# A change to a kernel

A Trainium2 kernel in Tile. Each change is traced through the code before it is run; then its result is given, and at the end why.

## The inputs

The reference program's inputs, by name, type and shape:

~~~text
x: float32 [8, 512, 256]
ctx_768: float32 [8, 64, 192]
mask_BxS2_bk0: bool [8, 64]
mask_BxS_bf1: bool [8, 512]
mask_BxS2_bf1: bool [8, 64]
L0_xattn_W_q: float32 [256, 512]
L0_xattn_W_k: float32 [192, 512]
L0_xattn_W_v: float32 [192, 512]
L0_xattn_W_o: float32 [512, 256]
L0_xattn_b_o: float32 [256]
L0_ffn_expert_sel: float32 [16, 256]
L0_ffn_keys: float32 [16, 256, 64]
L0_ffn_values: float32 [16, 64, 256]
L0_ffn_route_scale: float32 [1]
L1_xattn_Wq: float32 [256, 128]
L1_xattn_Wk: float32 [192, 128]
L1_xattn_Wv: float32 [192, 256]
L1_xattn_W_film_in: float32 [256, 512]
L1_xattn_b_film_in: float32 [512]
L1_xattn_W_film_out: float32 [256, 512]
L1_xattn_b_film_out: float32 [512]
L1_xattn_g_norm_in: float32 [256]
L1_xattn_b_norm_in: float32 [256]
L1_xattn_g_norm_out: float32 [256]
L1_xattn_b_norm_out: float32 [256]
L1_xattn_g_ffn: float32 [256]
L1_xattn_b_ffn: float32 [256]
L1_xattn_W1: float32 [256, 1024]
L1_xattn_b1: float32 [1024]
L1_xattn_W2: float32 [1024, 256]
L1_xattn_b2: float32 [256]
L1_xattn_log_dt: float32 [256]
L1_xattn_A_re: float32 [256, 64]
L1_xattn_A_im: float32 [256, 64]
L1_xattn_C_re: float32 [256, 64]
L1_xattn_C_im: float32 [256, 64]
L1_xattn_D_skip: float32 [256]
L1_xattn_mod_gate: float32 []
L1_ffn_gate_w: float32 [8, 256]
L1_ffn_ln_gamma: float32 [256]
L1_ffn_ln_beta: float32 [256]
L1_ffn_fc1s: float32 [8, 1024, 256]
L1_ffn_b1s: float32 [8, 1024]
L1_ffn_fc2s: float32 [8, 256, 1024]
L1_ffn_b2s: float32 [8, 256]
~~~

## The kernel

This version passes the check below. Parts that the changes do not touch are left out, as marked.

~~~python
import math
from types import SimpleNamespace
from contextlib import ExitStack
import concourse.bass as bass
import concourse.tile as tile
from concourse import mybir
from concourse._compat import with_exitstack
from concourse.masks import make_identity
F32 = mybir.dt.float32
I32 = mybir.dt.int32
U8 = mybir.dt.uint8
F16 = mybir.dt.float16
BF16 = mybir.dt.bfloat16
AF = mybir.ActivationFunctionType
ALU = mybir.AluOpType
AX = mybir.AxisListType
PSUM = bass.MemoryType.PSUM
DRAM = bass.MemoryType.DRAM
P = 128
B, S, D = 8, 512, 256
NT = B * S
TPB = S // P
NTILE = NT // P
SC, DC = 64, 192
H0, H1 = 8, 4
NE0, NE1 = 16, 8
FF = 1024
NF = FF // P
NSTATE = 64
KTOP0 = 4
KTOP1 = 32
CAP = NT // NE1
NQ = CAP // P
ROW = D + NE1
EPS = 1e-5
FMAX = 3.4028234663852886e38
PAD = -1e30
OUT_OF_LIST = 1024.0
TOK_SHIFT = 2048.0
IN_TIME = (0, 1, 3, 2)
SEARCH_ROUNDS = 13
ROUND = 12582912.0
INV2PI = 1.0 / (2.0 * math.pi)
PI_A = 6.28125
PI_B = 2.0 * math.pi - PI_A
SIN_MAX = 3.1415925
LN2_A = 0.693359375
LN2_B = math.log(2.0) - LN2_A
@with_exitstack
def xattn_ffn_two_layers(ctx: ExitStack, tc: tile.TileContext, a: dict, out: bass.AP):
    nc = tc.nc
    def pool(stack, name, bufs=1, **kw):
        return stack.enter_context(tc.tile_pool(name=name, bufs=bufs, **kw))
    const = pool(ctx, "const")
    pt = pool(ctx, "pt", 2, space=PSUM)
    pm = pool(ctx, "pm", 4, space=PSUM)
    po = pool(ctx, "po", 2, space=PSUM)
    small = pool(ctx, "small", 4)
    dram = pool(ctx, "dram", 1, space=DRAM)
    def ps_t():
        return pt.tile([P, 512], F32, name="ps_t")
    def ps_m():
        return pm.tile([P, 512], F32, name="ps_m")
    def ps_o():
        return po.tile([P, 512], F32, name="ps_o")
    def load(p, name, src, shape, dtype=F32, eng=None):
        t = p.tile(shape, dtype, name=name)
        (eng or nc.sync).dma_start(t, src)
        return t
    def spread_row(p, name, src, eng=None):
        return load(p, name, src.partition_broadcast(P), [P, src.shape[0]], F32, eng)
    def bcast(ap, shape):
        return ap.to_broadcast(shape)
    def tiles(b):
        return slice(b * TPB, (b + 1) * TPB)
    xr = a["x"].rearrange("(t p) d -> p t d", p=P)
    outr = out.rearrange("(t p) d -> p t d", p=P)
    mid_x = dram.tile([NT, D], F32, name="mid_x")
    midr = mid_x.rearrange("(t p) d -> p t d", p=P)
    tab = dram.tile([NT, ROW], F32, name="tab")
    tabr = tab.rearrange("(t p) d -> p t d", p=P)
    ident = const.tile([P, P], F32, name="ident")
    make_identity(nc, ident)
    ident_h = const.tile([P, P], BF16, name="ident_h")
    nc.vector.tensor_copy(ident_h, ident)
    mhalf = const.tile([P, 1], F32, name="mhalf")
    nc.gpsimd.memset(mhalf, -0.5)
    Kf = const.tile([P, 12, D], F32, name="Kf")
    scores = const.tile([P, NTILE, NE1], F32, name="scores")
    def key_bias(p, src, name):
        m8 = p.tile([P, B * SC], U8, name=name + "_u8")
        nc.scalar.dma_start(m8, src.partition_broadcast(P))
        mb = p.tile([P, B * SC], F32, name=name)
        nc.vector.tensor_scalar(mb, m8, 1.0, FMAX, ALU.subtract, ALU.mult)
        return mb
    def inv_sqrt(dst, var):
        nc.gpsimd.tensor_scalar(dst, var, EPS, None, ALU.add)
        nc.gpsimd.tensor_tensor(dst, dst, bcast(mhalf, dst.shape), ALU.pow)
    class Norm:
        def __init__(self, name, twice=False):
            self.mv = const.tile([P, NTILE, 2], F32, name="mv_" + name)
            self.rs = const.tile([P, NTILE], F32, name="rs_" + name)
            self.nm = const.tile([P, NTILE], F32, name="nm_" + name)
            self.r2 = const.tile([P, NTILE], F32, name="r2_" + name) if twice else None
        def rows(self, src, t):
            st = small.tile([P, 6], F32, name="bnst")
            nc.vector.bn_stats(st, src)
            nc.vector.bn_aggr(self.mv[:, t, :], st)
        def close(self, b):
            sl = tiles(b)
            inv_sqrt(self.rs[:, sl], self.mv[:, sl, 1])
            nc.vector.scalar_tensor_tensor(
                self.nm[:, sl], self.mv[:, sl, 0], -1.0, self.rs[:, sl], ALU.mult, ALU.mult
            )
            if self.r2 is not None:
                r2 = self.r2[:, sl]
                nc.gpsimd.tensor_tensor(r2, self.rs[:, sl], self.rs[:, sl], ALU.mult)
                nc.gpsimd.tensor_tensor(r2, r2, self.mv[:, sl, 1], ALU.mult)
                inv_sqrt(r2, r2)
        def apply(self, dst, src, t):
            nc.scalar.activation(
                dst, src, AF.Identity, bias=self.nm[:, t : t + 1], scale=self.rs[:, t : t + 1]
            )
    n_a0, n_f0, n_f1, n_out = Norm("a0"), Norm("f0"), Norm("f1"), Norm("out")
    n_a1, n_z = Norm("a1", True), Norm("z", True)
    def transposed(p, rows, name, evict=None):
# ... lines 127 to 131 left out
        dst = p.tile([P, D // P, S], F32, name=name)
# ... lines 133 to 138 left out
    def mm(ps, pairs):
        n = len(pairs)
        for i, (lhsT, rhs) in enumerate(pairs):
            nc.tensor.matmul(ps, lhsT, rhs, start=(i == 0), stop=(i == n - 1))
    def emit(parts):
        due = []
        for i, (g, n, t0, t1) in enumerate(parts):
            due += [(t0 + (t1 - t0) * (k + 0.5) / n, i) for k in range(n)]
        for _, i in sorted(due):
            next(parts[i][0], None)
        for p in parts:
            assert next(p[0], "done") == "done", p
    def two_layers(first, rhs):
        acc = [ps_o() for _ in range(TPB // 2)]
        for f in range(NF):
            h = first(f)
            yield
            for j in range(TPB):
                nc.tensor.matmul(
# ... lines 158 to 162 left out
                )
            yield
        return [v.rearrange("p (i d) -> p i d", i=2) for v in acc]
    eb = pool(ctx, "early_b")
    kblk = eb.tile([P, B, H1, SC], F32, name="kblk")
    nc.gpsimd.memset(kblk, 0.0)
    V1T = eb.tile([P, 2, B * SC], F32, name="V1T")
    sr, sl = ExitStack(), ExitStack()
    fw = pool(sr, "f0_c", side="right")
    xa = pool(sr, "xa", 3, side="right")
    f0t = pool(sr, "f0_t", 2, side="right")
    xs = {}
    def load_x(b):
        xs[b] = xa.tile([P, TPB, D], F32, name="xa")
        nc.sync.dma_start(xs[b], xr[:, tiles(b), :])
    load_x(0)
    cw = pool(sl, "a0_c")
    M0 = cw.tile([P, 2, B, H0, SC], F32, name="M0")
    VO = cw.tile([P, B, H0 // 2, D], F32, name="VO")
    with ExitStack() as s0:
# ... lines 183 to 198 left out
        kT = wp.tile([P, 4, B * SC], F32, name="kT")
        vT = wp.tile([P, 4, B * SC], F32, name="vT")
# ... lines 201 to 211 left out
        for b in range(B):
            for hp in range(2):
                ps = ps_m()
                for g in range(2):
                    for r0 in (0, 64):
                        c = 2 * hp + g
                        mm(
                            ps[r0 : r0 + 64, g * D : (g + 1) * D],
                            [(vT[r0 : r0 + 64, c, b * SC : (b + 1) * SC], wo[r0 : r0 + 64, c, :])],
                        )
                nc.vector.tensor_copy(VO[:, b, 2 * hp : 2 * hp + 2, :], ps.rearrange("p (g d) -> p g d", g=2))
        ps = ps_m()
        mm(ps, [(wk1[:, c, :], ctxT[:, c, :]) for c in range(2)])
        for h in range(H1):
            r = slice(32 * h, 32 * h + 32)
            nc.scalar.copy(kblk[r, :, h, :], ps[r].rearrange("p (b j) -> p b j", b=B))
        for m in range(2):
            ps = ps_m()
            mm(ps, [(wv1[:, c, m * P : (m + 1) * P], ctxT[:, c, :]) for c in range(2)])
            nc.scalar.copy(V1T[:, m, :], ps)
    spread = fw.tile([3 * NE0, NF, P], BF16, name="spread")
    with ExitStack() as st:
        sp_i = pool(st, "f0_i").tile([3 * NE0, FF], I32, name="sp_i")
        nc.gpsimd.iota(sp_i, [[1, NE0], [0, 64]], base=3 * NE0, channel_multiplier=-1)
        nc.vector.tensor_scalar(sp_i, sp_i, NE0 - 1, None, ALU.bitwise_and)
        nc.vector.tensor_scalar(spread.rearrange("p f n -> p (f n)"), sp_i, 0.0, None, ALU.is_equal)
    def conv_kernel(stack):
        kg = pool(stack, "kg")
        shp = [P, D]
        dskip = kg.tile([1, D], F32, name="dskip")
        Kt = kg.tile([P, TPB, D], F32, name="Kt")
        jv = kg.tile([P, 32], F32, name="jv")
        hv = kg.tile([P, 16], F32, name="hv")
        ph = kg.tile([P, 1], F32, name="ph")
        av = kg.tile(shp, F32, name="av")
        bv = kg.tile(shp, F32, name="bv")
        uc = kg.tile(shp, F32, name="uc")
        us = kg.tile(shp, F32, name="us")
        U = kg.tile([P, D // 2, 16], F32, name="U")
        kts = []
        def tt(o, i0, i1, op, eng=nc.vector):
            eng.tensor_tensor(o, i0, i1, op)
        def ts(o, i0, s1, s2, op0, op1=ALU.bypass, eng=nc.vector):
            eng.tensor_scalar(o, i0, s1, s2, op0, op1)
        def reduced(k, w):
            ts(k, w, INV2PI, ROUND, ALU.mult, ALU.add)
            ts(k, k, ROUND, None, ALU.subtract)
            nc.vector.scalar_tensor_tensor(w, k, -PI_A, w, ALU.mult, ALU.add)
            nc.vector.scalar_tensor_tensor(w, k, -PI_B, w, ALU.mult, ALU.add)
            ts(w, w, SIN_MAX, -SIN_MAX, ALU.min, ALU.max)
        def params():
            nc.sync.dma_start(dskip, a["D_skip"].rearrange("(o d) -> o d", o=1))
            nc.gpsimd.iota(jv, [[1, 32]], base=0, channel_multiplier=0, allow_small_or_imprecise_dtypes=True)
            nc.gpsimd.iota(hv, [[32, 16]], base=0, channel_multiplier=0, allow_small_or_imprecise_dtypes=True)
            nc.gpsimd.memset(ph[0:64], math.pi / 2)
            nc.gpsimd.memset(ph[64:128], 0.0)
            with ExitStack() as sp:
                params_in(pool(sp, "kp"))
            kts.append(pool(stack, "kt"))
        def params_in(kp):
            ldt = spread_row(kp, "ldt", a["log_dt"])
            are = load(kp, "are", a["A_re"], shp)
            aim = load(kp, "aim", a["A_im"], shp)
            cre = load(kp, "cre", a["C_re"], shp)
            cim = load(kp, "cim", a["C_im"], shp)
            k, r, p, dt, den, t2 = (kp.tile(shp, F32, name="kp_%d" % i) for i in range(6))
            ki = kp.tile(shp, I32, name="kp_i")
            ts(k, ldt, 1.0 / math.log(2.0), ROUND, ALU.mult, ALU.add)
            ts(k, k, ROUND, None, ALU.subtract)
            ts(k, k, -126.0, 127.0, ALU.max, ALU.min)
            nc.vector.scalar_tensor_tensor(r, k, -LN2_A, ldt, ALU.mult, ALU.add)
            nc.vector.scalar_tensor_tensor(r, k, -LN2_B, r, ALU.mult, ALU.add)
            ts(p, r, 1.0 / 8.0, 1.0, ALU.mult, ALU.add)
            for n in range(7, 0, -1):
                tt(p, p, r, ALU.mult)
                ts(p, p, 1.0 / n, 1.0, ALU.mult, ALU.add)
            ts(ki, k, 127.0, 8388608.0, ALU.add, ALU.mult)
            tt(dt, p, ki.bitcast(F32), ALU.mult)
            tt(av, dt, are, ALU.mult)
            tt(bv, dt, aim, ALU.mult)
            em1, wb, wh = k, r, p
            nc.scalar.activation(em1, av, AF.Tanh, scale=0.5)
            ts(den, em1, -1.0, 1.0, ALU.mult, ALU.add)
            nc.vector.reciprocal(den, den)
            tt(em1, em1, den, ALU.mult)
            ts(em1, em1, 2.0, None, ALU.mult)
            ts(wb, bv, 1.0, None, ALU.mult)
            ts(wh, bv, 0.5, None, ALU.mult)
            reduced(ldt, wb)
            reduced(t2, wh)
            nc.scalar.activation(wb, wb, AF.Sin)
            nc.scalar.activation(wh, wh, AF.Sin)
            q, er, ei = dt, wh, wb
            tt(q, wh, wh, ALU.mult)
            ts(q, q, 2.0, None, ALU.mult)
            ts(er, q, -1.0, 1.0, ALU.mult, ALU.add)
            tt(er, er, em1, ALU.mult)
            tt(er, er, q, ALU.subtract)
            nc.vector.scalar_tensor_tensor(ei, em1, 1.0, wb, ALU.add, ALU.mult)
            nr, ni, t1 = dt, ldt, k
            tt(nr, cre, er, ALU.mult)
            tt(t1, cim, ei, ALU.mult)
            tt(nr, nr, t1, ALU.subtract)
            tt(ni, cre, ei, ALU.mult)
            tt(t1, cim, er, ALU.mult)
            tt(ni, ni, t1, ALU.add)
            tt(t1, are, are, ALU.mult)
            tt(t2, aim, aim, ALU.mult)
            tt(t1, t1, t2, ALU.add)
            nc.vector.reciprocal(den, t1)
            dcr, dci = cre, cim
            tt(dcr, nr, are, ALU.mult)
            tt(t1, ni, aim, ALU.mult)
            tt(dcr, dcr, t1, ALU.add)
            tt(dcr, dcr, den, ALU.mult)
            tt(dci, ni, are, ALU.mult)
            tt(t1, nr, aim, ALU.mult)
            tt(dci, dci, t1, ALU.subtract)
            tt(dci, dci, den, ALU.mult)
            ts(uc[0:64], dcr[0:64], 2.0, None, ALU.mult)
            ts(us[0:64], dci[0:64], -2.0, None, ALU.mult)
            ts(uc[64:128], dci[64:128], -2.0, None, ALU.mult)
            ts(us[64:128], dcr[64:128], -2.0, None, ALU.mult)
        def u_part(c):
            n = 64
            d0 = c * n
            shape = [P, n, 16]
            dsl = slice(d0, d0 + n)
            def per_d(v):
                return bcast(v[:, dsl].unsqueeze(2), shape)
            hb = bcast(hv.unsqueeze(1), shape)
            e = kts[0].tile(shape, F32, name="k_e")
            w = kts[0].tile(shape, F32, name="k_w")
            cs = kts[0].tile(shape, F32, name="k_c")
            tt(e, per_d(av), hb, ALU.mult)
            tt(w, per_d(bv), hb, ALU.mult)
            nc.scalar.activation(e, e, AF.Exp)
            reduced(kts[0].tile(shape, F32, name="k_k"), w)
            nc.scalar.activation(cs, w, AF.Sin, scale=0.5)
            nc.scalar.activation(w, w, AF.Sin)
            tt(cs, cs, cs, ALU.mult)
            ts(cs, cs, -2.0, 1.0, ALU.mult, ALU.add)
            tt(cs, cs, per_d(uc), ALU.mult)
            tt(w, w, per_d(us), ALU.mult)
            tt(cs, cs, w, ALU.add)
            tt(U[:, d0 % (D // 2) : d0 % (D // 2) + n, :], cs, e, ALU.mult)
        def v_part(c):
            n = 32
            d0 = c * n
            shape = [P, n, 32]
            dsl = slice(d0, d0 + n)
            def per_d(v):
                return bcast(v[:, dsl].unsqueeze(2), shape)
            jb = bcast(jv.unsqueeze(1), shape)
            e = kts[0].tile(shape, F32, name="k_e")
            w = kts[0].tile(shape, F32, name="k_w")
            tt(e, per_d(av), jb, ALU.mult)
            tt(w, per_d(bv), jb, ALU.mult)
            ts(w, w, ph, None, ALU.add)
            nc.scalar.activation(e, e, AF.Exp)
            reduced(kts[0].tile(shape, F32, name="k_k"), w)
            nc.scalar.activation(w, w, AF.Sin)
            tt(e, e, w, ALU.mult)
            ps = ps_m()
            for d in range(n):
                mm(ps[0:32, d * 16 : (d + 1) * 16], [(e[:, d, :], U[:, (d0 + d) % (D // 2), :])])
            src = ps[0:32, :].rearrange("p (d a q) -> p q a d", d=32, q=4)
            for q in range(4):
                nc.vector.tensor_copy(Kt[q * 32 : (q + 1) * 32, :, d0 : d0 + n], src[:, q, :, :])
        def transform():
            FW = []
            for j, name in enumerate(("k_e", "k_w", "k_c", "k_k")):
                FW.append(kts[0].tile([P, 1024], F32, name=name))
                nc.sync.dma_start(FW[-1], a["FW"].rearrange("(j p) k -> p j k", p=P)[:, j, :])
            tt(Kt[0:1, 0, :], Kt[0:1, 0, :], dskip, ALU.add)
            for f in range(8):
                ps = ps_m()
                mm(ps[:, :D], [(FW[j][:, f * P : (f + 1) * P], Kt[:, j, :]) for j in range(TPB)])
                nc.scalar.copy(Kf[:, f, :], ps[:, :D])
            nc.vector.tensor_copy(Kf[:, 8:12, :], Kf[:, 0:4, :])
            nc.vector.tensor_copy(Kf[0:1, 8, :], Kf[0:1, 4, :])
            nc.vector.memset(Kf[0:1, 4, :], 0.0)
        steps = [params]
        for half in range(2):
            steps += [lambda c=c: u_part(c) for c in (2 * half, 2 * half + 1)]
            steps += [lambda c=c: v_part(c) for c in range(4 * half, 4 * half + 4)]
        return steps + [transform]
    a0t = pool(sl, "a0_t", 2)
    def attend0(b):
        xb = xs[b]
        for j in range(TPB):
            n_a0.rows(xb[:, j, :], b * TPB + j)
        n_a0.close(b)
        def rows(j):
            xn = a0t.tile([P, D], F32, name="xn")
            n_a0.apply(xn, xb[:, j, :], b * TPB + j)
            nc.gpsimd.tensor_tensor(xb[:, j, :], xb[:, j, :], bo, ALU.add)
            return xn
        yield
        xnT = transposed(a0t, rows, "xnT")
        yield
        def weights(j):
            ps = ps_m()
            mm(
                ps,
                [
                    (xnT[:, k, j * P : (j + 1) * P], M0[:, k, b, :, :].rearrange("p h j -> p (h j)"))
                    for k in range(2)
                ],
            )
            sc = a0t.tile([P, H0, SC], F32, name="sc", bufs=3)
            nc.vector.scalar_tensor_tensor(
                sc,
                ps.rearrange("p (h j) -> p h j", h=H0),
                0.125,
                bcast(mb0[:, b * SC : (b + 1) * SC].unsqueeze(1), [P, H0, SC]),
                ALU.mult,
                ALU.add,
            )
            mx = small.tile([P, H0], F32, name="mx0")
            nc.vector.tensor_reduce(mx, sc, AX.X, ALU.max)
            nc.vector.tensor_tensor(sc, sc, bcast(mx.unsqueeze(2), [P, H0, SC]), ALU.subtract)
            nc.scalar.activation(sc, sc, AF.Exp)
            sm = small.tile([P, H0], F32, name="sm0")
            nc.vector.tensor_reduce(sm, sc, AX.X, ALU.add)
            nc.vector.reciprocal(sm, sm)
            nc.gpsimd.tensor_tensor(sc, sc, bcast(sm.unsqueeze(2), [P, H0, SC]), ALU.mult)
            return sc
        def values(j, sc):
            pe = ps_t()
            scf = sc.rearrange("p h j -> p (h j)")
            for q in range(4):
                nc.tensor.transpose(pe[:, q * P : (q + 1) * P], scf[:, q * P : (q + 1) * P], ident)
            eT = a0t.tile([P, 4, P], F32, name="eT")
            nc.scalar.copy(eT.rearrange("p q t -> p (q t)"), pe)
            ps = ps_m()
            mm(ps[:, :D], [(eT[:, q, :], VO[:, b, q, :]) for q in range(4)])
            nc.vector.tensor_tensor(xb[:, j, :], ps[:, :D], xb[:, j, :], ALU.add)
            n_f0.rows(xb[:, j, :], b * TPB + j)
        scs = {}
        for j in range(TPB + 1):
            if j < TPB:
                scs[j] = weights(j)
                yield
            if j > 0:
                values(j - 1, scs.pop(j - 1))
                yield
        n_f0.close(b)
    routed = {}
    def route0(b):
        xb = xs[b]
        def rows(j):
            xn = f0t.tile([P, D], F32, name="xn")
            n_f0.apply(xn, xb[:, j, :], b * TPB + j)
            return xn
        xnT = transposed(f0t, rows, "xnT")
        yield
        psr = ps_m()
        for j in range(TPB):
# ... lines 471 to 474 left out
        NP = NE0 + 8 - KTOP0
        lg = f0t.tile([P, TPB, NP], F32, name="lg")
        nc.gpsimd.memset(lg[:, :, NE0:NP], PAD)
        nc.vector.tensor_copy(lg[:, :, 0:NE0], psr[:, : TPB * NE0].rearrange("p (j e) -> p j e", j=TPB))
        w = f0t.tile([P, TPB, NE0], F32, name="w")
        nc.scalar.activation(w, lg[:, :, 0:NE0], AF.Sigmoid)
        m8 = f0t.tile([P, TPB, 8], F32, name="m8")
        wrk = f0t.tile([P, TPB, NP], F32, name="wrk")
        for j in range(TPB):
            nc.vector.max(m8[:, j, :], lg[:, j, :])
        nc.vector.memset(m8[:, :, KTOP0:8], PAD)
        for j in range(TPB):
            nc.vector.match_replace(wrk[:, j, :], m8[:, j, :], lg[:, j, :], 2.0 * PAD)
        sel = f0t.tile([P, TPB, NE0], F32, name="sel")
        nc.vector.tensor_tensor(sel, wrk[:, :, 0:NE0], lg[:, :, 0:NE0], ALU.not_equal)
        nc.vector.tensor_tensor(w, w, sel, ALU.mult)
        sm = small.tile([P, TPB], F32, name="sm1")
        nc.vector.tensor_reduce(sm, w, AX.X, ALU.add)
        nc.vector.tensor_scalar(sm, sm, 1e-9, None, ALU.max)
        nc.vector.reciprocal(sm, sm)
        nc.vector.tensor_tensor(w, w, bcast(sm.unsqueeze(2), [P, TPB, NE0]), ALU.mult)
        nc.vector.tensor_scalar(w, w, rsc, None, ALU.mult)
        w3 = f0t.tile([P, TPB, 3, NE0], BF16, name="w3")
        for i in range(3):
            nc.vector.tensor_copy(w3[:, :, i, :], w)
            if i < 2:
                nc.vector.tensor_tensor(w, w, w3[:, :, i, :], ALU.subtract)
        yield
        pw = pt.tile([P, 1024], BF16, name="ps_t")
        for j in range(TPB):
            nc.tensor.transpose(
                pw[: 3 * NE0, j * P : (j + 1) * P], w3[:, j].rearrange("p i e -> p (i e)"), ident_h
            )
        wT = f0t.tile([3 * NE0, S], BF16, name="wT")
        nc.scalar.copy(wT, pw[: 3 * NE0, :S])
        routed[b] = xnT, wT
    def experts0(b):
        xb = xs[b]
        xnT, wT = routed.pop(b)
        def first(f):
            ps = ps_m()
            mm(ps, [(keys[:, k, f * P : (f + 1) * P], xnT[:, k, :]) for k in range(2)])
            wB = ps_m()
            mm(wB, [(spread[:, f, :], wT)])
            h = f0t.tile([P, S], F32, name="hT", bufs=4)
            nc.scalar.activation(h, ps, AF.Relu)
            nc.vector.tensor_tensor(h, h, wB, ALU.mult)
            return h
        for i, acc in enumerate((yield from two_layers(first, vals))):
            pair = xb[:, 2 * i : 2 * i + 2, :]
            nc.vector.tensor_tensor(pair, acc, pair, ALU.add)
            for j in (2 * i, 2 * i + 1):
                n_a1.rows(xb[:, j, :], b * TPB + j)
        n_a1.close(b)
        nc.sync.dma_start(midr[:, tiles(b), :], xb)
    steps = conv_kernel(sl)
    def build():
        for step in steps:
            step()
            yield
    def staged(b):
        load_x(b)
        yield
    ns = SimpleNamespace()
    s2l, s2r, sx = ExitStack(), ExitStack(), ExitStack()
    def convolving():
        sl.close()
        ns.xb_p = pool(sx, "xb", 4)
        ns.xi_p = pool(sx, "xi", 4)
        a1c = ns.a1c = pool(s2l, "a1_c")
        ns.wq1 = load(a1c, "wq1", a["Wq1"].rearrange("(k p) n -> p k n", p=P), [P, 2, P])
        gate = ns.gate = spread_row(a1c, "gate", a["mod_gate"])
        ns.mb1 = key_bias(a1c, a["mask2"], "mb1")
        tm8 = load(a1c, "tm8", a["tmask"], [P, NTILE], U8)
        ns.tm = a1c.tile([P, NTILE], F32, name="tm")
        nc.vector.tensor_scalar(ns.tm, tm8, 1.0 / H1, None, ALU.mult)
        with ExitStack() as st:
            tmp = pool(st, "a1_w")
            gb = [spread_row(tmp, n, a[n]) for n in ("g_in", "b_in")]
            ns.films = {
                "in": film_weights(tmp, "W_fi", "b_fi", "Fin", gb),
                "out": film_weights(tmp, "W_fo", "b_fo", "Fout"),
            }
        ns.FX = load(a1c, "FX", a["FX"].rearrange("(j p) k -> p j k", p=P), [P, 2, 1024])
        ns.a1t = pool(s2l, "a1_t", 2)
        ns.cvt = pool(s2l, "cv_t", 2)
    def dense():
        sr.close()
        late = pool(s2r, "late", side="right")
        ns.IW = load(late, "IW", a["IW"].rearrange("(f p) t -> p f t", p=P), [P, 8, 2 * P])
        ns.w1 = load(late, "w1", a["W1"].rearrange("(k p) n -> p k n", p=P), [P, 2, FF])
        ns.w2 = load(late, "w2", a["W2"].rearrange("(c p) n -> p c n", p=P), [P, NF, D])
        ns.gff = load(late, "gff", a["g_ffn"], [P, 2])
        ns.bff = load(late, "bff", a["b_ffn"], [P, 2])
        ns.b1 = load(late, "b1", a["b1"], [P, NF])
        ns.b2 = spread_row(late, "b2", a["b2"])
        ns.gout = spread_row(late, "gout", a["g_out"])
        ns.bout = spread_row(late, "bout", a["b_out"])
        ns.gwT = load(late, "gwT", a["gwT"].rearrange("(k p) n -> p k n", p=P), [P, 2, NE1])
        ns.f1t = pool(s2r, "f1_t", 2, side="right")
        ns.zt_p = pool(s2r, "z_t", side="right")
    def film_weights(tmp, wname, bname, name, gb=None):
        w = load(ns.a1c, name + "_w", a[wname].rearrange("(k p) n -> p k n", p=P), [P, 2, 2 * D])
        brow = ns.a1c.tile([65, 2 * D], F32, name=name + "_b")
        nc.sync.dma_start(brow[64:65, :], a[bname].rearrange("(o d) -> o d", o=1))
        nc.vector.tensor_scalar(brow[64:65, :], brow[64:65, :], ns.gate[64:65, :], None, ALU.mult)
        nc.vector.tensor_scalar(brow[64:65, :D], brow[64:65, :D], 1.0, None, ALU.add)
        nc.vector.tensor_scalar(w, w, ns.gate, None, ALU.mult)
        if gb is not None:
            for rows, v in ((slice(0, P), w), (slice(64, 65), brow[64:65].unsqueeze(1))):
                n = rows.stop - rows.start
                s, h = v[:, :, :D], v[:, :, D:]
                g, b_ = (bcast(t[rows].unsqueeze(1), [n, v.shape[1], D]) for t in gb)
                t = tmp.tile([P, 2, D], F32, name=name + "_t")[rows, : v.shape[1]]
                nc.vector.tensor_tensor(t, s, b_, ALU.mult)
# ... lines 590 to 592 left out
    def film(which, b):
        w, brow = ns.films[which]
        ps = ps_m()
        mm(ps[0:SC, :], [(V1T[:, k, b * SC : (b + 1) * SC], w[:, k, :]) for k in range(2)])
        F = ns.a1t.tile([65, 2 * D], F32, name="F" + which, bufs=1)
        nc.scalar.copy(F[0:SC, :], ps[0:SC, :])
        nc.gpsimd.tensor_copy(F[64:65, :], brow[64:65, :])
        return F
    xbs, xis, ams = {}, {}, {}
    def attend1(b):
        xb = xbs[b] = ns.xb_p.tile([P, TPB, D], F32, name="xb")
        nc.sync.dma_start(xb, midr[:, tiles(b), :])
        xi = xis[b] = ns.xi_p.tile([P, TPB, D], F32, name="xi")
        def rows(j):
            n_a1.apply(xi[:, j, :], xb[:, j, :], b * TPB + j)
            return xi[:, j, :]
# ... lines 609 to 611 left out
        qT = ns.a1t.tile([P, S], F32, name="qT")
        nc.scalar.copy(qT, psq)
        yield
        am = ns.a1t.tile([P, TPB, SC], F32, name="am")
        scs = []
        for j in range(TPB):
# ... lines 618 to 622 left out
            sc = ns.a1t.tile([P, H1, SC], F32, name="sc1", bufs=5)
# ... lines 624 to 631 left out
            scs.append(sc)
        yield
        for j in range(TPB):
            t = b * TPB + j
            sc = scs[j]
            wrk = ns.a1t.tile([P, H1, SC], F32, name="wrk1", bufs=3)
            top = ns.a1t.tile([P, H1, KTOP1], F32, name="top", bufs=3)
            sm = small.tile([P, H1], F32, name="sm2")
            nmx = small.tile([P, H1], F32, name="nmx")
            for i in range(0, KTOP1, 8):
# ... lines 642 to 646 left out
                if i == 0:
                    nc.vector.tensor_scalar(nmx, top[:, :, 0], -1.0, None, ALU.mult)
                yield
            nc.vector.tensor_tensor(wrk, wrk, sc, ALU.not_equal)
            for h in range(H1):
# ... lines 652 to 659 left out
            nc.vector.tensor_reduce(am[:, j, :], sc.rearrange("p h j -> p j h"), AX.X, ALU.add)
        yield
        Fin = film("in", b)
        pa = ps_t()
        for j in range(TPB):
            nc.tensor.transpose(pa[0:SC, j * P : (j + 1) * P], am[:, j, :], ident)
        amT = ams[b] = ns.a1t.tile([65, S], F32, name="amT")
# ... lines 667 to 677 left out
    def convolve(b):
        xb, xi, amT = xbs[b], xis[b], ams.pop(b)
        Fout = film("out", b)
        fold = [ns.cvt.tile([P, 2, D], F32, name="fold%d" % i, bufs=1) for i in range(2)]
        nc.vector.tensor_tensor(fold[0], xi[:, 0:2, :], xi[:, 2:4, :], ALU.add)
        nc.gpsimd.tensor_tensor(fold[1], xi[:, 0:2, :], xi[:, 2:4, :], ALU.subtract)
        yield
        yf = [None] * 8
        for f in range(4):
            ps = ps_m()
            for c in range(2):
                mm(
                    ps[:, c * D : (c + 1) * D],
                    [
                        (ns.FX[:, h, (4 * c + f) * P : (4 * c + f + 1) * P], fold[(c + f // 2) % 2][:, h, :])
                        for h in range(2)
                    ],
                )
            xf = ps.rearrange("p (c d) -> p c d", c=2)
            for o, (kk, op) in enumerate(((Kf8, ALU.subtract), (KfX, ALU.add))):
                t = ns.cvt.tile([P, 2, D], F32, name="t%d" % o)
                nc.vector.tensor_tensor(t, xf, kk[:, f], ALU.mult)
                y = ns.cvt.tile([P, D], F32, name="yf", bufs=10)
                nc.gpsimd.tensor_tensor(y, t[:, 0, :], t[:, 1, :], op)
                yf[4 * o + f] = y
            yield
        for h in range(2):
            ps = ps_m()
            for i, part in enumerate(((0, 1, 6, 7), (4, 5, 2, 3))):
                mm(ps[:, i * D : (i + 1) * D], [(ns.IW[:, f, h * P : (h + 1) * P], yf[f]) for f in part])
            yield
            even = ns.cvt.tile([P, D], F32, name="even")
            nc.scalar.copy(even, ps[:, :D])
            for j, op in ((h, ALU.add), (h + 2, ALU.subtract)):
                t = b * TPB + j
                yv = ns.cvt.tile([P, D], F32, name="yv")
                nc.vector.tensor_tensor(yv, even, ps[:, D:], op)
                u = ns.cvt.tile([P, D], F32, name="u")
                n_a1.apply(u, xb[:, j, :], t)
                psf = ps_m()
                mm(psf, [(amT[:, j * P : (j + 1) * P], Fout)])
                nc.vector.tensor_tensor(yv, yv, psf[:, :D], ALU.mult)
                nc.vector.tensor_tensor(yv, yv, psf[:, D:], ALU.add)
                nc.gpsimd.tensor_tensor(xi[:, j, :], yv, u, ALU.add)
                n_f1.rows(xi[:, j, :], t)
                yield
        n_f1.close(b)
    def dense1(b):
        xi = xis[b]
        def rows(j):
            hn = ns.f1t.tile([P, D], F32, name="hn")
            n_f1.apply(hn, xi[:, j, :], b * TPB + j)
            nc.gpsimd.tensor_tensor(xi[:, j, :], xi[:, j, :], ns.b2, ALU.add)
            return hn
        def affine(dst, src, k):
            nc.scalar.activation(dst, src, AF.Identity, bias=ns.bff[:, k : k + 1], scale=ns.gff[:, k : k + 1])
        hT = transposed(ns.f1t, rows, "hT1", affine)
        yield
        def first(f):
            ps = ps_m()
            mm(ps, [(ns.w1[:, k, f * P : (f + 1) * P], hT[:, k, :]) for k in range(2)])
            g = ns.f1t.tile([P, S], F32, name="gT", bufs=4)
            nc.scalar.activation(g, ps, AF.Gelu, bias=ns.b1[:, f : f + 1])
            return g
        for i, acc in enumerate((yield from two_layers(first, ns.w2))):
            pair = xi[:, 2 * i : 2 * i + 2, :]
            nc.vector.tensor_tensor(pair, acc, pair, ALU.add)
            for j in (2 * i, 2 * i + 1):
                n_out.rows(xi[:, j, :], b * TPB + j)
        n_out.close(b)
    def settle(b):
        xb, xi = xbs[b], xis[b]
        for j in range(TPB):
            t = b * TPB + j
            r = ns.zt_p.tile([P, D], F32, name="r_out", bufs=2)
            n_out.apply(r, xi[:, j, :], t)
            nc.gpsimd.tensor_tensor(r, r, ns.gout, ALU.mult)
            nc.gpsimd.tensor_tensor(r, r, ns.bout, ALU.add)
            nc.vector.tensor_tensor(xb[:, j, :], xb[:, j, :], r, ALU.add)
            n_z.rows(xb[:, j, :], t)
            yield
        n_z.close(b)
        z = zs[b] = ns.zt_p.tile([P, TPB, D], F32, name="z")
        for j in range(TPB):
            n_z.apply(z[:, j, :], xb[:, j, :], b * TPB + j)
            nc.gpsimd.tensor_tensor(xb[:, j, :], xb[:, j, :], z[:, j, :], ALU.add)
    zs = {}
    def offer(b):
        xis.pop(b)
        xb, z = xbs.pop(b), zs.pop(b)
        zT = transposed(ns.zt_p, lambda j: z[:, j, :], "zT")
        yield
        zt = ns.zt_p.tile([P, TPB, ROW], F32, name="zt")
        for j in range(TPB):
            t = b * TPB + j
            nc.scalar.activation(zt[:, j, :D], z[:, j, :], AF.Identity, scale=n_z.r2[:, t : t + 1])
        ps = ps_m()
        for i, j in enumerate(IN_TIME):
            mm(
                ps[:, i * NE1 : (i + 1) * NE1],
                [(zT[:, k, j * P : (j + 1) * P], ns.gwT[:, k, :]) for k in range(2)],
            )
        sl = tiles(b)
        nc.scalar.activation(scores[:, sl, :], ps[:, : TPB * NE1].rearrange("p (j e) -> p j e", j=TPB), AF.Tanh)
        nc.vector.tensor_scalar(scores[:, sl, :], scores[:, sl, :], 1.0, 0.5, ALU.add, ALU.mult)
        nc.sync.dma_start(outr[:, sl, :], xb)
        nc.gpsimd.tensor_copy(zt[:, 0:2, D:], scores[:, b * TPB : b * TPB + 2, :])
        for i, j in enumerate(IN_TIME[2:]):
            nc.gpsimd.tensor_copy(zt[:, j, D:], scores[:, b * TPB + 2 + i, :])
        nc.sync.dma_start(tabr[:, sl, :], zt)
    def once(action):
        action()
        yield
    T2 = 8.0
    parts = [(build(), len(steps) + 1, 1.2, 7.8)]
    for b in range(B):
        parts += [
            (attend0(b), 11, b, b + 1),
            (route0(b), 3, b + 1.05, b + 1.35),
            (experts0(b), 17, b + 1.5, b + 2.4),
        ]
        if b >= 3:
            parts.append((staged(b), 2, b - 0.55, b - 0.45))
    parts += [(once(convolving), 1, T2, T2), (once(dense), 1, B + 1.45, B + 1.45)]
    for b in range(B):
        t = T2 + b
        parts += [
            (attend1(b), 20, t + 0.05, t + 1),
            (convolve(b), 12, t + 1.2, t + 2.2),
            (dense1(b), 18, t + 2.25, t + 3.25),
            (settle(b), 5, t + 3.3, t + 3.45),
            (offer(b), 3, t + 3.7, t + 3.9),
        ]
    parts.append((once(s2l.close), 1, T2 + B + 1.25, T2 + B + 1.25))
    emit(parts)
    s2r.close()
    sx.close()
    last = pool(ctx, "last")
    gam = load(last, "gam", a["gamma"], [P, 2])
    bet = load(last, "bet", a["beta"], [P, 2])
    bb1 = load(last, "bb1", a["b1s"], [P, NE1 * NF])
    bb2 = last.tile([P, NE1, D], F32, name="bb2")
    nc.sync.dma_start(bb2.rearrange("p e d -> p (e d)"), a["b2s"].partition_broadcast(P))
    iota_a = last.tile([P, P], F16, name="iota_a")
    nc.gpsimd.iota(iota_a, [[1, P]], base=0, channel_multiplier=0, allow_small_or_imprecise_dtypes=True)
    tok = last.tile([P, NTILE], F32, name="tok")
    tok4 = tok.rearrange("p (b i) -> p b i", i=TPB)
    for i, j in enumerate(IN_TIME):
        nc.gpsimd.iota(
            tok4[:, :, i],
            [[S, B]],
            base=j * P - int(TOK_SHIFT),
            channel_multiplier=1,
            allow_small_or_imprecise_dtypes=True,
        )
    ones_h = last.tile([P, P], F16, name="ones_h")
    nc.gpsimd.memset(ones_h, 1.0)
    behind = last.tile([P, P], F16, name="behind")
    nc.gpsimd.memset(behind, -1.0)
    nc.gpsimd.affine_select(
        out=behind, in_=behind, compare_op=ALU.is_ge, fill=0.0, base=0, pattern=[[-1, P]], channel_multiplier=1
    )
    behind_m = last.tile([P, P], F16, name="behind_m")
    nc.gpsimd.memset(behind_m, -1.0)
    nc.gpsimd.affine_select(
        out=behind_m, in_=behind_m, compare_op=ALU.is_ge, fill=0.0, base=0, pattern=[[1, P]], channel_multiplier=-1
    )
    same_i = last.tile([P, P], I32, name="same_i")
    nc.gpsimd.iota(same_i, [[1, P]], base=P, channel_multiplier=-1)
    nc.vector.tensor_scalar(same_i, same_i, NE1 - 1, None, ALU.bitwise_and)
    same = last.tile([P, P], F16, name="same")
    nc.vector.tensor_scalar(same, same_i, 0.0, None, ALU.is_equal)
    third = last.tile([P, 3], F32, name="third")
    nc.gpsimd.iota(third, [[1, 3]], base=1, channel_multiplier=0, allow_small_or_imprecise_dtypes=True)
    step = last.tile([P, SEARCH_ROUNDS, 3], F32, name="step")
    for r in range(SEARCH_ROUNDS):
        nc.vector.tensor_scalar(step[:, r, :], third, 2.0 ** (-1 - 2 * r), None, ALU.mult)
    wpool = pool(ctx, "fc_w", 2)
    def fc_weights(e):
        f1 = wpool.tile([P, 2, FF], F32, name="fc1")
        nc.sync.dma_start(f1, a["fc1T"][e].rearrange("(k p) n -> p k n", p=P))
        f2 = wpool.tile([P, NF, D], F32, name="fc2")
        nc.sync.dma_start(f2, a["fc2T"][e].rearrange("(c p) n -> p c n", p=P))
        return f1, f2
    fcs = {e: fc_weights(e) for e in range(2)}
    scores_f = scores.rearrange("p t e -> p (t e)")
    sT = last.tile([P, 2 * P], F32, name="sT")
# ... lines 865 to 868 left out
    thr = last.tile([P, 1], F32, name="thr")
    nc.vector.memset(thr, 0.0)
    for r in range(SEARCH_ROUNDS):
        cand = small.tile([P, 3], F32, name="cand")
        nc.vector.tensor_scalar(cand, step[:, r, :], thr, None, ALU.add)
        cnt = small.tile([P, 3], F32, name="cnt")
        for i in range(3):
            ge = small.tile([P, 2 * P], F16, name="ge")
# ... lines 877 to 879 left out
        cnt_h = small.tile([P, 3], F16, name="cnt_h")
# ... lines 881 to 883 left out
        ok = small.tile([P, 3], F32, name="ok")
        taken = small.tile([P, 1], F32, name="taken")
        nc.vector.tensor_scalar(ok, pso[:, :3], CAP - 0.5, None, ALU.is_ge, ALU.add, accum_out=taken)
        nc.vector.scalar_tensor_tensor(thr, taken, 2.0 ** (-1 - 2 * r), thr, ALU.mult, ALU.add)
    thr_w = last.tile([P, P], F32, name="thr_w")
# ... lines 889 to 893 left out
    slot = last.tile(shp, F16, name="slot")
    tokq = last.tile([P, NE1, NTILE, NQ], F16, name="tokq")
    with ExitStack() as s7:
        sp = pool(s7, "sel_p")
        cat = sp.tile([P, 2, NE1, NTILE], F16, name="cat")
        tb = sp.tile([P, NE1], F32, name="tb")
# ... lines 900 to 911 left out
        seg = sp.tile([P, 2 * NE1, NTILE], F32, name="seg")
        nc.gpsimd.memset(seg, 1.0)
        nc.gpsimd.memset(seg[:, :, 0:1], 0.0)
        run = sp.tile([P, 2, NE1, NTILE], F32, name="run")
# ... lines 916 to 919 left out
        pos2 = sp.tile([P, 2, NE1, NTILE], F32, name="pos2")
# ... lines 921 to 926 left out
        pos = sp.tile(shp, I32, name="pos")
        nc.vector.scalar_tensor_tensor(pos, pos2[:, 0], OUT_OF_LIST, pos2[:, 1], ALU.add, ALU.add)
        part = sp.tile([P, 2, NE1, NTILE], I32, name="part")
# ... lines 930 to 939 left out
    def listed(e):
        hot = wk2.tile([P, NTILE, P], F16, name="hot")
# ... lines 942 to 949 left out
        idx = wk2.tile([P, NQ], I32, name="idx", bufs=3)
        nc.vector.tensor_scalar(idx, pso[:, :NQ], TOK_SHIFT, None, ALU.add)
        ys = []
        for q in range(NQ):
            y = yp.tile([P, ROW], F32, name="y")
# ... lines 955 to 963 left out
    for e in range(NE1):
# ... lines 965 to 968 left out
        def affine(dst, src, k):
            nc.scalar.activation(dst, src, AF.Identity, bias=bet[:, k : k + 1], scale=gam[:, k : k + 1])
        yT = transposed(wk2, lambda q, ys=ys: ys[q], "yT", affine)
        gT = wk2.tile([P, NF, CAP], F32, name="gT2")
        for f in range(NF):
# ... lines 974 to 977 left out
        for q in range(NQ):
            pso = ps_o()
            mm(pso[:, :D], [(gT[:, f, q * P : (q + 1) * P], f2[:, f, :]) for f in range(NF)])
            o = wk2.tile([P, D], F32, name="o", bufs=2 * NQ)
# ... lines 982 to 992 left out
def _places():
    import numpy as np
    p = np.arange(P)
    return np.concatenate([p, P + p, S - 1 - p, S - P - 1 - p])
# ... lines 997 to 1018 left out
    def c(v):
        return np.ascontiguousarray(v)
    def cols(v):
        return c(v.reshape(-1, P).T)
    def twice(v):
        return c(np.concatenate([v.T, v.T], axis=0))
# ... lines 1025 to 1076 left out
def kernel(**inputs):
    import concourse.bacc as bacc
    from concourse.bass_utils import run_bass_kernel_spmd
    arrays = _layout(inputs)
    nc = bacc.Bacc("TRN2", target_bir_lowering=False, num_devices=1)
    args = {
        n: nc.dram_tensor(f"in_{n}", v.shape, mybir.dt.from_np(v.dtype), kind="ExternalInput").ap()
        for n, v in arrays.items()
    }
    out = nc.dram_tensor("out_0", (NT, D), F32, kind="ExternalOutput").ap()
# ... lines 1087 to 1094 left out
~~~

## The check

Each version is built for the chip and then run in the instruction-level simulator with its race detector on. The run must end, and the outputs must be finite and agree with the reference within bounds. A version can fail by a data race, a semaphore race, a deadlock, NaN or inf, wrong values, a read of memory that it has not written, or a refusal by the build. The simulator fills memory that was never written with NaN and refuses most reads of bytes that still belong to an earlier tile. Tile gives a tile its slot at its first write; tiles of one tag take their slots in the order in which the code first writes them, while other ready work may be reordered; a deadlock over slots is found when the kernel is built.

## Change 1, to the kernel above

~~~diff
--- before.py
+++ after.py
@@ -39,6 +39,7 @@
 TOK_SHIFT = 2048.0
 IN_TIME = (0, 1, 3, 2)
 SEARCH_ROUNDS = 13
+BUILD_STEPS = 158
 ROUND = 12582912.0
 INV2PI = 1.0 / (2.0 * math.pi)
 PI_A = 6.28125
@@ -255,9 +256,13 @@
             eng.tensor_scalar(o, i0, s1, s2, op0, op1)
         def reduced(k, w):
             ts(k, w, INV2PI, ROUND, ALU.mult, ALU.add)
+            yield
             ts(k, k, ROUND, None, ALU.subtract)
+            yield
             nc.vector.scalar_tensor_tensor(w, k, -PI_A, w, ALU.mult, ALU.add)
+            yield
             nc.vector.scalar_tensor_tensor(w, k, -PI_B, w, ALU.mult, ALU.add)
+            yield
             ts(w, w, SIN_MAX, -SIN_MAX, ALU.min, ALU.max)
         def params():
             nc.sync.dma_start(dskip, a["D_skip"].rearrange("(o d) -> o d", o=1))
@@ -266,7 +271,7 @@
             nc.gpsimd.memset(ph[0:64], math.pi / 2)
             nc.gpsimd.memset(ph[64:128], 0.0)
             with ExitStack() as sp:
-                params_in(pool(sp, "kp"))
+                yield from params_in(pool(sp, "kp"))
             kts.append(pool(stack, "kt"))
         def params_in(kp):
             ldt = spread_row(kp, "ldt", a["log_dt"])
@@ -282,13 +287,16 @@
             nc.vector.scalar_tensor_tensor(r, k, -LN2_A, ldt, ALU.mult, ALU.add)
             nc.vector.scalar_tensor_tensor(r, k, -LN2_B, r, ALU.mult, ALU.add)
             ts(p, r, 1.0 / 8.0, 1.0, ALU.mult, ALU.add)
+            yield
             for n in range(7, 0, -1):
                 tt(p, p, r, ALU.mult)
                 ts(p, p, 1.0 / n, 1.0, ALU.mult, ALU.add)
+                yield
             ts(ki, k, 127.0, 8388608.0, ALU.add, ALU.mult)
             tt(dt, p, ki.bitcast(F32), ALU.mult)
             tt(av, dt, are, ALU.mult)
             tt(bv, dt, aim, ALU.mult)
+            yield
             em1, wb, wh = k, r, p
             nc.scalar.activation(em1, av, AF.Tanh, scale=0.5)
             ts(den, em1, -1.0, 1.0, ALU.mult, ALU.add)
@@ -296,41 +304,50 @@
             tt(em1, em1, den, ALU.mult)
             ts(em1, em1, 2.0, None, ALU.mult)
             ts(wb, bv, 1.0, None, ALU.mult)
+            yield
             ts(wh, bv, 0.5, None, ALU.mult)
-            reduced(ldt, wb)
-            reduced(t2, wh)
+            yield from reduced(ldt, wb)
+            yield
+            yield from reduced(t2, wh)
             nc.scalar.activation(wb, wb, AF.Sin)
             nc.scalar.activation(wh, wh, AF.Sin)
             q, er, ei = dt, wh, wb
             tt(q, wh, wh, ALU.mult)
+            yield
             ts(q, q, 2.0, None, ALU.mult)
             ts(er, q, -1.0, 1.0, ALU.mult, ALU.add)
             tt(er, er, em1, ALU.mult)
             tt(er, er, q, ALU.subtract)
+            yield
             nc.vector.scalar_tensor_tensor(ei, em1, 1.0, wb, ALU.add, ALU.mult)
             nr, ni, t1 = dt, ldt, k
             tt(nr, cre, er, ALU.mult)
             tt(t1, cim, ei, ALU.mult)
             tt(nr, nr, t1, ALU.subtract)
             tt(ni, cre, ei, ALU.mult)
+            yield
             tt(t1, cim, er, ALU.mult)
             tt(ni, ni, t1, ALU.add)
             tt(t1, are, are, ALU.mult)
             tt(t2, aim, aim, ALU.mult)
+            yield
             tt(t1, t1, t2, ALU.add)
             nc.vector.reciprocal(den, t1)
             dcr, dci = cre, cim
             tt(dcr, nr, are, ALU.mult)
             tt(t1, ni, aim, ALU.mult)
             tt(dcr, dcr, t1, ALU.add)
+            yield
             tt(dcr, dcr, den, ALU.mult)
             tt(dci, ni, are, ALU.mult)
             tt(t1, nr, aim, ALU.mult)
             tt(dci, dci, t1, ALU.subtract)
+            yield
             tt(dci, dci, den, ALU.mult)
             ts(uc[0:64], dcr[0:64], 2.0, None, ALU.mult)
             ts(us[0:64], dci[0:64], -2.0, None, ALU.mult)
             ts(uc[64:128], dci[64:128], -2.0, None, ALU.mult)
+            yield
             ts(us[64:128], dcr[64:128], -2.0, None, ALU.mult)
         def u_part(c):
             n = 64
@@ -344,17 +361,26 @@
             w = kts[0].tile(shape, F32, name="k_w")
             cs = kts[0].tile(shape, F32, name="k_c")
             tt(e, per_d(av), hb, ALU.mult)
+            yield
             tt(w, per_d(bv), hb, ALU.mult)
+            yield
             nc.scalar.activation(e, e, AF.Exp)
-            reduced(kts[0].tile(shape, F32, name="k_k"), w)
+            yield from reduced(kts[0].tile(shape, F32, name="k_k"), w)
+            yield
             nc.scalar.activation(cs, w, AF.Sin, scale=0.5)
             nc.scalar.activation(w, w, AF.Sin)
             tt(cs, cs, cs, ALU.mult)
+            yield
             ts(cs, cs, -2.0, 1.0, ALU.mult, ALU.add)
+            yield
             tt(cs, cs, per_d(uc), ALU.mult)
+            yield
             tt(w, w, per_d(us), ALU.mult)
+            yield
             tt(cs, cs, w, ALU.add)
+            yield
             tt(U[:, d0 % (D // 2) : d0 % (D // 2) + n, :], cs, e, ALU.mult)
+            yield
         def v_part(c):
             n = 32
             d0 = c * n
@@ -366,12 +392,17 @@
             e = kts[0].tile(shape, F32, name="k_e")
             w = kts[0].tile(shape, F32, name="k_w")
             tt(e, per_d(av), jb, ALU.mult)
+            yield
             tt(w, per_d(bv), jb, ALU.mult)
+            yield
             ts(w, w, ph, None, ALU.add)
+            yield
             nc.scalar.activation(e, e, AF.Exp)
-            reduced(kts[0].tile(shape, F32, name="k_k"), w)
+            yield from reduced(kts[0].tile(shape, F32, name="k_k"), w)
+            yield
             nc.scalar.activation(w, w, AF.Sin)
             tt(e, e, w, ALU.mult)
+            yield
             ps = ps_m()
             for d in range(n):
                 mm(ps[0:32, d * 16 : (d + 1) * 16], [(e[:, d, :], U[:, (d0 + d) % (D // 2), :])])
@@ -388,14 +419,17 @@
                 ps = ps_m()
                 mm(ps[:, :D], [(FW[j][:, f * P : (f + 1) * P], Kt[:, j, :]) for j in range(TPB)])
                 nc.scalar.copy(Kf[:, f, :], ps[:, :D])
+                yield
             nc.vector.tensor_copy(Kf[:, 8:12, :], Kf[:, 0:4, :])
             nc.vector.tensor_copy(Kf[0:1, 8, :], Kf[0:1, 4, :])
             nc.vector.memset(Kf[0:1, 4, :], 0.0)
-        steps = [params]
+        yield from params()
         for half in range(2):
-            steps += [lambda c=c: u_part(c) for c in (2 * half, 2 * half + 1)]
-            steps += [lambda c=c: v_part(c) for c in range(4 * half, 4 * half + 4)]
-        return steps + [transform]
+            for c in (2 * half, 2 * half + 1):
+                yield from u_part(c)
+            for c in range(4 * half, 4 * half + 4):
+                yield from v_part(c)
+        yield from transform()
     a0t = pool(sl, "a0_t", 2)
     def attend0(b):
         xb = xs[b]
@@ -527,11 +561,7 @@
                 n_a1.rows(xb[:, j, :], b * TPB + j)
         n_a1.close(b)
         nc.sync.dma_start(midr[:, tiles(b), :], xb)
-    steps = conv_kernel(sl)
-    def build():
-        for step in steps:
-            step()
-            yield
+    build = conv_kernel(sl)
     def staged(b):
         load_x(b)
         yield
@@ -789,7 +819,7 @@
         action()
         yield
     T2 = 8.0
-    parts = [(build(), len(steps) + 1, 1.2, 7.8)]
+    parts = [(build, BUILD_STEPS, 1.2, 7.8)]
     for b in range(B):
         parts += [
             (attend0(b), 11, b, b + 1),
@@ -806,7 +836,7 @@
             (convolve(b), 12, t + 1.2, t + 2.2),
             (dense1(b), 18, t + 2.25, t + 3.25),
             (settle(b), 5, t + 3.3, t + 3.45),
-            (offer(b), 3, t + 3.7, t + 3.9),
+            (offer(b), 2, t + 3.7, t + 3.9),
         ]
     parts.append((once(s2l.close), 1, T2 + B + 1.25, T2 + B + 1.25))
     emit(parts)
~~~

### Trace

1. Hunks in order.
 - `BUILD_STEPS = 158`: a new constant.
 - `reduced`: four `yield`s, so it is now a generator; operands unchanged.
 - `params`: `yield from params_in(pool(sp, "kp"))`, with the pool `kp` now open across yields.
 - `params_in`: yields added, and both `reduced` calls delegated.
 - `u_part`, `v_part`: yields added; tags `k_e`, `k_w`, `k_c`, `k_k` and the `ps_m` use unchanged.
 - `transform`: one `yield` per `f`, after `nc.scalar.copy(Kf[:, f, :], ps[:, :D])`.
 - End of `conv_kernel`: the step list becomes `yield from` calls, so the whole function is a generator.
 - `build = conv_kernel(sl)`: the wrapper `build()` and `steps` go.
 - `parts`: `(build, BUILD_STEPS, 1.2, 7.8)`.
 - `offer(b)`: count 3 becomes 2.

2. Is any delegated call left plain, so that a generator is created and never run? `reduced` is called four times in the printed code: `reduced(ldt, wb)`, `reduced(t2, wh)`, and once each in `u_part` and `v_part`. All four carry `yield from`. `params`, `params_in`, `u_part`, `v_part` and `transform` are each reached through `yield from`. No call is lost.

3. Pools. `pool(stack, "kg")` used to open when `conv_kernel(sl)` was called; now it opens at the first `next`, at 1.2 + 6.6·0.5/158 ≈ 1.22. Does another pool open or close in between, upsetting the nesting on `sl`? Before `emit` only empty ExitStacks are made. Within `emit`, pools change in `convolving` (8.0), `dense` (9.45) and the `s2l.close` part (17.25). The order is therefore still `a0_t`, `kg`, `kp` opened and closed, then `kt`, all before 8.0. The scheduled advances end at 1.2 + 6.6·157.5/158 ≈ 7.78. The set of open pools is that of the old order, so space does not grow.

4. Slots across yields. `kt` has one buffer per tag. In `u_part`, `k_e`, `k_w`, `k_c` and `k_k` are used only by the build generator itself, which runs in its own sequence; no other part takes these tags. In `v_part`, `ps = ps_m()` comes after the last yield, and its matmuls and four copies follow with no yield between. In `transform`, each `ps` is copied out before the yield. The build generator holds no `ps_m` tile across a switch of parts, so the new yields add no cyclic wait over the four `pm` slots.

5. `offer` with count 2. Its body has one `yield`, after `zT = transposed(...)`, which is a plain call. Call 1, at t + 3.75, reaches the yield; call 2, at t + 3.85, runs to the end. The old third call did nothing. `settle` ends by t + 3.45, before `zs.pop(b)`. This closes.

6. Is 158 enough for `build`? Yields counted by hand:
 - `reduced`: 4.
 - `params_in`: 1 after `ts(p, r, ...)`; 7 in the loop; 1 after `bv`; 1 after `wb`; 4 in `reduced(ldt, wb)`; 1; 4 in `reduced(t2, wh)`; then 7 more, after `q`, `er`, `ni`, `t2`, `dcr`, `dci` and `uc[64:128]`. Sum 26.
 - `u_part`: 2 + 4 + 1 + 6 = 13, times 4 = 52.
 - `v_part`: 3 + 4 + 1 + 1 = 9, times 8 = 72.
 - `transform`: 8.
 Total 26 + 52 + 72 + 8 = 158 yields.

7. What does `emit` do with n = 158 and 158 yields? It makes exactly 158 calls of `next(parts[i][0], None)`. Call 1 runs from the start to yield 1. Call 79 runs from yield 78 to yield 79. Call 158 runs from yield 157 to yield 158, which is the one after the `f = 7` copy. Code after yield 158 needs a 159th call. The old build had 14 steps and 14 yields, and its last step was complete before the last yield, so nothing was left over. `attend0` shows the usual count: 10 yields and n = 11.

8. What is left after yield 158? Three lines of `transform`:
 `nc.vector.tensor_copy(Kf[:, 8:12, :], Kf[:, 0:4, :])`
 `nc.vector.tensor_copy(Kf[0:1, 8, :], Kf[0:1, 4, :])`
 `nc.vector.memset(Kf[0:1, 4, :], 0.0)`
 Does the assertion catch this? `assert next(p[0], "done") == "done"` makes the 159th call, which runs these three lines and then exhausts the generator, giving "done". The assertion passes, and the lines are issued only after every scheduled part, the last being `offer(7)` at 15 + 3.85 = 18.85. `Kf` is in `const`, still open, so nothing refuses the late writes.

9. Who reads those bytes before? `convolve(0)` starts at 9.24, and its second call, at 9.33, runs `f = 0`: `nc.vector.tensor_tensor(t, xf, kk[:, f], ALU.mult)` for `Kf8` and `KfX`. The lines that define these two names are left out. What is printed: `Kf` has 12 blocks, `transform` fills blocks 0 to 7 one at a time, `kk[:, f]` must match `[P, 2, D]` for f = 0..3, and the second product is the crossed one that pairs with `ALU.add`. The only printed purpose of blocks 8 to 11, a copy of blocks 0 to 3, is that second operand, paired with blocks 4 to 7. Block 8 + f is thus read by every `convolve`.

10. Could Tile move the late copy ahead of these reads? Its dependencies follow the order in which the code issues accesses: the read comes first and the copy later, which gives a write-after-read edge and holds the copy back. So on every schedule `convolve(0)` reads `Kf[:, 8, :]` unwritten. No other printed line writes blocks 8 to 11, and `const` is the first pool opened, so no earlier printed tile lies beneath them. The simulator holds NaN there.

11. A second effect: `Kf[0:1, 4, :]` is still nonzero during the convolutions, since the memset comes late. That alone would give wrong finite values, but the unwritten block 8 is multiplied in the same `f = 0` pass.

12. Weighing. Pools, tags, PSUM use and the `offer` count close. The count 158 is one call short, which is certain and does not depend on the schedule. The forecast is a failure at the first `KfX` product of `convolve(0)`, a read of a `Kf` block that was never written; if the tool reports only the resulting value, it would appear as NaN. The cause is the unwritten read, ranked above the late memset.

Verdict before the run: it reads memory that it has not written, or goes out of bounds (chance of passing: 4 in 100).

### Result

The version read memory that it had not written, or went out of bounds.

~~~text
RuntimeError: Attempt to read data for sbuf tensor Kf_83 (id: 9) accessed memory that's partially uninitialized
~~~

## Trying a fix

Steps 6 to 9 found it: 158 yields need 159 calls. The message names `Kf_83`, the tensor `Kf`, and "partially uninitialized" fits blocks 8 to 11, unwritten while blocks 0 to 7 are filled. The suffix 83 and id 9 are labels, not counts.

~~~diff
--- before.py
+++ after.py
@@ -40,5 +40,5 @@
 IN_TIME = (0, 1, 3, 2)
 SEARCH_ROUNDS = 13
-BUILD_STEPS = 158
+BUILD_STEPS = 159
 ROUND = 12582912.0
 INV2PI = 1.0 / (2.0 * math.pi)
~~~

Call 159 falls at 1.2 + 6.6·158.5/159, about 7.78, so the three closing lines of `transform` are issued before `convolving` at 8.0 and before every `convolve`. That also puts the memset of block 4 in time. No pool, tag or yield changes; the earlier calls shift only slightly. A recount gives 26 + 52 + 72 + 8 = 158 yields again. What remains is a fault in interleaving that the first one hid, which seems unlikely. Chance of passing: 94 in 100.

The patched version passed the check.

The run confirms that one more scheduled call closes the fault; the patched version was not run on a chip. The patch cures it and gives up nothing of the change. That blocks 8 to 11 were the unwritten bytes still rests on the left-out lines of `Kf8` and `KfX`. The assertion in `emit` would still let a count that is one short pass; a count shorter than that leaves another yield, and the assertion fails.

## Why change 1 failed

The deciding rule comes from the code: the schedule in `emit` advances a part exactly `n` times, and a generator with code after its last yield needs one scheduled call more than it has yields. Before the change the last step, `transform`, ran whole before the wrapper's yield, so its last lines could not be left over. A chip would be harmed too: the code makes it multiply by bytes that do not hold the copied blocks. That was not run.

The trace in hindsight. The forecast was right. Steps 6 to 8 decided it, and their counts hold. With 12 calls of `convolve(0)` over 9.2 to 10.2, `f = 0` falls at about 9.33, as step 9 has it.

Step 9 inferred from printed lines, with `Kf8` and `KfX` left out, that blocks 8 to 11 are read. The message and the passing run support it. Step 11's second effect, the late `memset` of `Kf[0:1, 4, :]`, is absent from the patched version, where the 159th scheduled call runs it too. The doubt in step 12 about an unwritten read or a NaN value is settled as the unwritten read.

To carry over. When a step list becomes a generator driven a fixed number of times, count its yields and look at the code after the last one: here it needs one call more than there are yields. An assertion that itself calls `next` can run that tail late and still pass.
